# A change to a kernel

A Trainium2 kernel in raw Bass. Each change is traced through the code before it is run; then its result is given, and at the end why.

## The inputs

The reference program's inputs, by name, type and shape:

~~~text
x: float32 [8, 256, 288]
cond_1152: float32 [8, 288]
L0_cond_w_qkv: float32 [288, 864]
L0_cond_b_qkv: float32 [864]
L0_cond_w_proj: float32 [288, 288]
L0_cond_b_proj: float32 [288]
L0_cond_w_fc1: float32 [288, 1152]
L0_cond_b_fc1: float32 [1152]
L0_cond_w_fc2: float32 [1152, 288]
L0_cond_b_fc2: float32 [288]
L0_cond_w_ada: float32 [288, 1728]
L0_cond_b_ada: float32 [1728]
L1_cond_P: float32 [288, 64]
L1_cond_W: float32 [2016, 288]
L1_cond_b: float32 [2016]
~~~

## The kernel

This version passes the check below. Parts that the changes do not touch are left out, as marked.

~~~python
from contextlib import ExitStack
import numpy as np
import concourse.bass as bass
from concourse import mybir
B, N, D = 8, 256, 288
H = 16
HD = D // H
HID = 4 * D
R = 64
P128 = 128
KB, KP = 3, 96
NT = N // P128
FT = HID // P128
HG, GH = 4, 4
HEADS = [6, 5, 5]
STACK = 4 * HD
TAYLOR = 10
PER_SAMPLE_SQ = 3
SQUARINGS = (B - 1) * PER_SAMPLE_SQ
QR_STEPS = R // B
# ... lines 21 to 26 stand in the diff
CHUNKS = TRI_AT[-1] // WCHUNK
FACTOR_ROUNDS = 13
Q4 = B // 2
# ... lines 30 to 36 left out
def build(nc, t):
# ... lines 38 to 40 left out
    with ctx:
        def sb(name, shape, dt=f32, where=ctx):
            return where.enter_context(nc.sbuf_tensor(name, shape, dt))
        def sem(name):
            return ctx.enter_context(nc.semaphore(name))
        ident = sb("ident", [P128, P128])
# ... lines 47 to 49 left out
        wfc2_hi, wfc2_lo = sb("wfc2_hi", [P128, FT, D], f32r), sb("wfc2_lo", [P128, FT, D], f32r)
# ... lines 51 to 53 left out
        bfc1 = sb("bfc1", [P128, FT])
        bfc2 = sb("bfc2", [P128, D])
# ... lines 56 to 61 stand in the diff
        ones = sb("ones", [P128, R])
        eye2 = sb("eye2", [P128, R])
        striu = sb("striu", [R, R])
        bada = sb("bada", [KP, len(MOD) * KB])
        As, X, XT = (sb(n, [P128, Q4, R]) for n in ("As", "X", "XT"))
        keep = sb("keep", [P128, Q4, R], i32)
        norm1, scl = sb("norm1", [P128, Q4]), sb("scl", [P128, Q4])
        fi = sb("fi", [P128, SQUARINGS, Q4], i32)
# ... lines 70 to 76 stand in the diff
        G = sb("G", [R, R])
        small = sb("small", [R, 12])
# ... lines 79 to 82 left out
        raw_fc2 = sb("raw_fc2", [P128, FT, D], f32, setup_ctx)
        setup_ctx.close()
        q_st = sb("q_st", [P128, H, N], f32r)
# ... lines 86 to 96 left out
        xb = sb("xb", [P128, NT, D])
# ... lines 98 to 109 left out
        nm_hi, nm_lo = sb("nm_hi", [H, N], f32r), sb("nm_lo", [H, N], f32r)
# ... lines 111 to 118 left out
        UhT = late[0:R, 512:512 + D]
        Uh = late[0:KP, 832:832 + KB * R].rearrange("p (a j) -> p a j", a=KB)
        Gm, L, LT, ET, UT1, Xq = (o_nrm[0:R].rearrange("p g n -> p (g n)")[:, k * R:(k + 1) * R] for k in range(6))
# ... lines 122 to 124 left out
        x_back = q_st[:].bitcast(f32).rearrange("p h n -> p (h n)")
        x_fin = [x_back[:, n * NT * D:(n + 1) * NT * D].rearrange("p (t d) -> p t d", t=NT) for n in range(B - 1)] + [xb]
        y_sb = (xa, xn)
        v_sb = (o_raw[0:B, 0, :], o_raw[0:B, 1, :], gated[0:B, 0, 0:N], gated[0:B, 1, 0:N])
        bank = ctx.enter_context(nc.psum_tensor("bank", [P128, 8, 512], f32))
        gate_dram = nc.dram_tensor("gate_scratch", (B, 2 * D), f32).ap()
        v_dram = nc.dram_tensor("v_scratch", (B, TRI_AT[-1]), f32).ap()
        x3_dram = nc.dram_tensor("x3_scratch", (B, P128, NT, D), f32).ap()
# ... lines 133 to 139 stand in the diff
        st_pe prob_out pv_pe o_out sums_pe inv_out bc_pe nrm_out proj_pe gated1 x2_out
        gb2_out x2b_out fc1_pe gelu_out ghi_out glo_out fc2k_pe gated2 x3_out
        fin_in t3_pe x3t_out x3t_rest z_pe z_out rot_pe y_out"""
        S = {n: sem(n) for n in names.split()}
        y_stored = [sem(f"y_stored{i}") for i in range(2)]
# ... lines 145 to 151 stand in the diff
        def _(sp):
            def load(dst, src, s):
                sp.dma_start(dst, src).then_inc(s, 16)
            load(scond[:], t["condT"], S["cond_in"])
            load(wada[:, :, 0:2 * D], t["w_ada"][:, :, 0:2 * D], S["wada_in"])
            load(bada[:], t["b_ada"], S["wada_in"])
            load(xa[:], t["x"][0], S["xa_in"])
            load(ident[:], t["ident"], S["ident_in"])
            load(raw_qkv[:], t["w_qkv"], S["qkv_in"])
            load(wada[:, :, 2 * D:6 * D], t["w_ada"][:, :, 2 * D:6 * D], S["wada_rest"])
            load(gates[:], t["b_gate"], S["wada_rest"])
            load(raw_fc1[:], t["w_fc1"], S["fc1_in"])
            load(bqk[:], t["b_qk"], S["bias_in"])
# ... lines 165 to 170 stand in the diff
                load(wskew[:, c % 3], t["w_skew"][:, :, c * WCHUNK:(c + 1) * WCHUNK], wskew_in[c % 3])
            for c in range(3):
                skew_load(c)
            load(sel[:], t["sel"], S["consts"])
            load(thr[:], t["thr"], S["consts"])
            load(bskew[:], t["b_skew"], S["consts"])
            load(eye2[:], t["eye2"], S["consts"])
            load(striu[:], t["striu"], S["consts"])
            load(bv[:], t["b_v"].partition_broadcast(P128), S["bias_in"])
            load(bfc1[:], t["b_fc1"], S["bias_in"])
# ... lines 181 to 188 stand in the diff
            load(gate_bc[:], gate_dram[0, :].partition_broadcast(P128), S["gate_in"])
            sp.wait_ge(S["ones_set"], 1)
            sp.wait_ge(S["setup_done"], 1)
            load(k_st[STACK:STACK + 2, :, :].bitcast(f32), ones_r[:].bitcast(f32).unsqueeze(1).to_broadcast([2, H, N]),
                 S["ones_in"])
            def stack(n):
                at_least(sp, S["st_pe"], n * 8)
                for i in range(6):
                    h0, nh = sum(HEADS[:i // 2]), HEADS[i // 2]
                    dst = (q_st, k_st)[i % 2]
                    for low in range(2):
                        sp.wait_ge(S["qk_lo_out" if low else "qk_hi_out"], n * 6 + i + 1)
                        src = (qk_hi, qk_lo)[low]
                        for r in ((2 * low, 2 * low + 1) if i % 2 == 0 else (low, low + 2)):
# ... lines 203 to 210 stand in the diff
                sp.dma_start(xa[:], t["x"][n]).then_inc(S["xa_in"], 16)
            def x3_to_scratch(n):
                sp.wait_ge(S["x3_out"], (n + 1) * NT)
                sp.dma_start(x3_dram[n], xb[:]).then_inc(S["x3_stored"], 16)
            def next_xb(n):
                sp.dma_start(gate_bc[:], gate_dram[bass.ds(n, 1), :].rearrange("o d -> (o d)")
                             .partition_broadcast(P128)).then_inc(S["gate_in"], 16)
                sp.wait_ge(S["x3_stored"], n * 16)
                sp.dma_start(xb[:], t["x"][n]).then_inc(S["xb_in"], 16)
# ... lines 220 to 232 left out
            sp.wait_ge(S["st_pe"], B * 8)
            for n in range(B - 1):
                load(x_fin[n], x3_dram[n], S["fin_in"])
            for n in range(B):
                sp.wait_ge(S["y_out"], (n + 1) * NT)
                load(t["y"][n], y_sb[n % 2][:], y_stored[n % 2])
            for u in range(2):
                sp.wait_ge(y_stored[u], 16 * B // 2)
        @block.tensor
        def _(pe):
# ... lines 243 to 285 left out
            def exp_round(k):
                if k == 0:
                    pe.wait_ge(S["skew_out"], 1)
                    last = turned(6, XT)
                else:
                    pe.wait_ge(S["exp_out"], k)
                    if k == 1:
                        last = halves(lambda p: bank[p, 6, 0:Q4 * R], lambda p: ones[p, :],
                                      lambda p: X[p].rearrange("p b j -> p (b j)"))
                    elif k < EXP_ROUNDS - 1:
                        last = per_sample(6, 0, As, X)
                    else:
                        last = turned(6, X)
                last.then_inc(S["exp_pe"], 1)
            def square(s):
                by_register(pe, S["exp_out"], s + EXP_ROUNDS, S["passed_pe"])
                per_sample(6, 0, XT, X)
                per_sample(6, Q4 * R, X, XT).then_inc(S["exp_pe"], 1)
# ... lines 304 to 309 stand in the diff
                    for kb in range(KB):
                        last = pe.transpose(bank[0:KP, 6, kb * R:(kb + 1) * R], UhT[:, kb * KP:(kb + 1) * KP],
                                            ident[0:R, 0:R])
# ... lines 313 to 315 left out
                elif k == 2:
                    last = pe.transpose(bank[0:R, 6, 0:R], L, ident[0:R, 0:R])
# ... lines 318 to 335 left out
                last.then_inc(S["fac_pe"], 1)
# ... lines 337 to 346 left out
            def qk(n, i):
                if i == 0:
                    pe.wait_ge(S["h1_out"], (n + 1) * KB)
                h0, nh = sum(HEADS[:i // 2]), HEADS[i // 2]
                c = i % 2 * D + h0 * HD
                if i >= 4:
                    pe.wait_ge(S["qk_lo_out"], n * 6 + i - 3)
                for kb in range(KB):
                    last = mm3(bank[0:nh * HD, 2 + i % 4, 0:N],
                               (wqkv_hi[:, kb, c:c + nh * HD], wqkv_lo[:, kb, c:c + nh * HD]),
                               (h1_hi[:, kb, :], h1_lo[:, kb, :]), kb == 0, kb == KB - 1)
                last.then_inc(S["qk_pe"], 1)
# ... lines 359 to 365 left out
            def max_scores(n, h):
                i = 0 if h < HEADS[0] else (1 if h < HEADS[0] + HEADS[1] else 2)
                if h in (0, HEADS[0], HEADS[0] + HEADS[1]):
                    pe.wait_ge(stack_in[2 * i], (n + 1) * 64)
                    pe.wait_ge(stack_in[2 * i + 1], (n + 1) * 64)
                if h >= 2:
                    pe.wait_ge(S["max_out"], n * H + h - 1)
                for tt in range(NT):
                    last = mm(bank[:, 4 + h % 2, tt * N:(tt + 1) * N], q_st[0:STACK, h, tt * P128:(tt + 1) * P128],
                              k_st[0:STACK, h, :], True, True)
# ... lines 376 to 382 stand in the diff
            def scores(n, i):
                if i == 0:
                    pe.wait_ge(S["nm_in"], (n + 1) * 32)
# ... lines 386 to 388 left out
                for hh in range(2):
                    for tt in range(NT):
                        last = mm(bank[:, 2 + i % 2 * 2 + hh, tt * N:(tt + 1) * N],
                                  k_st[:, 2 * i + hh, tt * P128:(tt + 1) * P128], q_st[0:STACK + 2, 2 * i + hh, :], True, True)
                last.then_inc(S["st_pe"], 1)
            def pv(n, g):
                pe.wait_ge(S["prob_out"], n * 8 + 2 * g + 2)
                if g == 0:
# ... lines 397 to 403 stand in the diff
                    for j in range(GH):
                        h = GH * g + j
# ... lines 406 to 428 left out
            def t2(n):
                pe.wait_ge(S["xn2"], (n + 1) * NT)
                transpose_rows(4, xn, S["t2_pe"])
            def fc1(n, j):
                if j == 0:
                    pe.wait_ge(S["h2_out"], (n + 1) * KB)
                if j >= 2:
                    pe.wait_ge(S["gelu_out"], n * FT + j - 1)
# ... lines 437 to 441 left out
            def fc2(n, k):
                pe.wait_ge(S["glo_out"], n * FT + k + 1)
# ... lines 444 to 448 left out
            def attention(n, last_attention):
                scores(n, 0)
                scores(n, 1)
                qr(n, 5, 7)
                scores(n, 2)
                scores(n, 3)
                pv(n, 0)
                scores(n, 4)
                scores(n, 5)
                sums(n, 0)
                pe.wait_ge(S["v_out"], (n + 1) * NT)
                at_least(pe, S["x3_out"], n * NT)
                qr(n, 6, 1)
                pv(n, 1)
# ... lines 463 to 469 stand in the diff
                pv(n, 2)
                spread(n, 1)
                if not last_attention:
                    pe.wait_ge(S["h32_1"], (n + 2) * KB)
                qr(n, 7, 1)
                sums(n, 2)
# ... lines 476 to 488 stand in the diff
                    qk(n, k)
                pe.wait_ge(S["qk_lo_out"], n * 6 + 4)
                t2(i)
                qr(n, 1, 7)
                pe.wait_ge(S["x2_out"], (i + 1) * NT)
                v(n)
# ... lines 495 to 505 stand in the diff
                        max_scores(n, h)
                    if j in (1, 3, 5):
                        qr(n, 2 + j // 2, 7)
                    if j in (2, 4, 6):
                        square(i * PER_SAMPLE_SQ + (j // 2 - 1))
                fc2(i, FT - 2)
                fc2(i, FT - 1)
                attention(n, last_attention)
# ... lines 514 to 523 left out
            for c in range(CHUNKS):
                skew(c)
            pe.wait_ge(S["v_copied"], CHUNKS)
# ... lines 527 to 553 stand in the diff
                step(i, False)
# ... lines 555 to 561 stand in the diff
            pe.wait_ge(S["x2_out"], (n + 1) * NT)
            for j in range(1, FT):
# ... lines 564 to 567 left out
            factor(FT - 1)
            fc2(n, FT - 2)
# ... lines 570 to 591 left out
            pe.wait_ge(S["fac_out"], FACTOR_ROUNDS + 1)
# ... lines 593 to 603 left out
        def _(act):
            def split(raw, hi, arrived, done):
                act.wait_ge(S[arrived], 16)
                act.activation(hi[:], raw[:], ACT.Copy).then_inc(S[done], 1)
            def h1(n):
                for kb in range(KB):
                    act.wait_ge(S["h32_1"], n * KB + (kb + 1))
                    act.activation(h1_hi[:, kb, :], h32[:, kb, :], ACT.Copy).then_inc(S["hhi1"], 1)
            def qk(n, tiles=range(6)):
                for i in tiles:
                    nh = HEADS[i // 2]
                    act.wait_ge(S["qk_pe"], n * 6 + i + 1)
# ... lines 616 to 621 stand in the diff
                    act.activation(h2_hi[:, kb, :], h32[:, kb, :], ACT.Copy).then_inc(S["hhi2"], 1)
            def exp(n, i):
                act.wait_ge(S["st_pe"], n * 8 + i + 1)
                at_least(act, S["pv_pe"], n * HG + i // 2 - 1 if i >= 4 else n * HG)
                act.activation(probs[:, i % 4].rearrange("p h t n -> p (h t n)"),
                               bank[:, 2 + i % 2 * 2:4 + i % 2 * 2, :].rearrange("p h n -> p (h n)"),
                               ACT.Exp, scale=float(HD) ** -0.5).then_inc(S["prob_out"], 1)
            def o_copy(n, g):
                act.wait_ge(S["pv_pe"], n * HG + g + 1)
# ... lines 631 to 640 stand in the diff
                exp(n, 7)
# ... lines 642 to 649 stand in the diff
                        act.wait_ge(S["fc2k_pe"], n * FT + j - 2)
                    act.activation(g32[:, j % NG, :], bank[:, 2 + j % 2, 0:N], ACT.Gelu_apprx_tanh,
# ... lines 652 to 662 stand in the diff
            h1(0)
            split(raw_fc1, wfc1_hi, "fc1_in", "hi_fc1")
            split(raw_fc2, wfc2_hi, "fc2_in", "hi_fc2")
            for c in range(CHUNKS):
                act.wait_ge(S["skew_pe"], c + 1)
                if c >= 4:
                    act.wait_ge(v_stored[c % 4], c // 4 * 16)
                act.activation(v_sb[c % 4], bank[0:B, 6 + c % 2, 0:WCHUNK], ACT.Copy).then_inc(S["v_copied"], 1)
                act.wait_ge(S["v_copied"], c + 1)
# ... lines 672 to 692 stand in the diff
                    act.wait_ge(S["z_pe"], n - 1)
                act.activation(x3T[n % 2][:, 2, :], bank[0:KP, 2 * (n % 2) + 1, 0:N], ACT.Copy).then_inc(S["x3t_rest"], 1)
            x3_turned(0)
            x3_turned(1)
            for n in range(B):
# ... lines 698 to 700 left out
                act.activation(z_sb[n % 2], bank[0:R, 4 + n % 2, 0:N], ACT.Copy).then_inc(S["z_out"], 1)
# ... lines 702 to 704 left out
        def _(pool):
            def rstd_of(w, n, mv_sem, eps_sem, out_sem):
                by_register(pool, mv_sem, (n + 1) * NT, S["passed_pool"])
                pool.tensor_scalar(rstd[:, w, :], mv[:, w, :, 1], LN_EPS, None, ALU.add).then_inc(eps_sem, 1)
# ... lines 709 to 711 left out
            def root(n, k):
                pool.wait_ge(S["norm_out"], n * QR_STEPS + (k + 1))
                pool.tensor_tensor(small[:, 0:1], small[:, 1:2], power[0:R, 1:2],
                                   ALU.pow).then_inc(S["root_out"], 1)
            def x2_bias(n):
                pool.wait_ge(S["gate_in"], (n + 1) * 16)
                pool.tensor_tensor(gb2[:], gate_bc[:, D:2 * D], bfc2[:], ALU.mult).then_inc(S["gb2_out"], 1)
                pool.wait_ge(S["gb2_out"], n + 1)
                pool.wait_ge(S["xn2"], (n + 1) * NT)
                pool.tensor_tensor(xb[:], xb[:], gb2[:].unsqueeze(1).to_broadcast([P128, NT, D]),
                                   ALU.add).then_inc(S["x2b_out"], 1)
            def g_low(n, j):
                pool.wait_ge(S["ghi_out"], n * FT + j + 1)
                pool.tensor_tensor(g_lo[:, j % NG, :], g32[:, j % NG, :], g_hi[:, j % NG, :].bitcast(f32),
                                   ALU.subtract).then_inc(S["glo_out"], 1)
            def attention(n, last_attention):
                if not last_attention:
                    rstd_of(0, n + 1, S["mv1"], S["eps1"], S["rstd1"])
                for k in range(5, 8):
                    root(n, k)
            def step(i, last_attention):
                n = i + 1
                root(n, 0)
                rstd_of(1, i, S["mv2"], S["eps2"], S["rstd2"])
                root(n, 1)
                x2_bias(i)
                for j in range(FT):
                    g_low(i, j)
                    if j in (1, 3, 5):
# ... lines 741 to 747 stand in the diff
            pool.wait_ge(S["pool_set"], 1)
            rstd_of(0, 0, S["mv1"], S["eps1"], S["rstd1"])
            for k in range(5):
                root(0, k)
            attention(0, False)
# ... lines 753 to 760 left out
        def _(dve):
            links = [0]
            def link(ins):
                links[0] += 1
                ins.then_inc(S["link"], 1)
                dve.wait_ge(S["link"], links[0])
            def split_low(raw, hi, lo, done, out):
                dve.wait_ge(S[done], 1)
                dve.tensor_tensor(lo[:], raw[:], hi[:].bitcast(f32), ALU.subtract).then_inc(S[out], 1)
# ... lines 770 to 772 left out
            def skew_bias():
                dve.wait_ge(S["xt_in"], R // TRI * 2 * 16)
                dve.tensor_tensor(XT[:], XT[:], bskew[:].unsqueeze(1).to_broadcast([P128, Q4, R]),
                                  ALU.add).then_inc(S["skew_out"], 1)
                dve.wait_ge(S["skew_out"], 1)
            def exp_round(k):
                dve.wait_ge(S["exp_pe"], k + 1)
                if k == 0:
                    link(dve.tensor_tensor(As[:], XT[:], matrices(6), ALU.subtract))
                    last = dve.scalar_tensor_tensor(X[:], As[:], -1.0, As[:], ALU.mult, ALU.max)
                elif k == 1:
                    thr_q = thr[:].unsqueeze(1).to_broadcast([P128, Q4, SQUARINGS])
                    link(dve.tensor_reduce(norm1[:], matrices(6), AX.X, ALU.max))
                    link(dve.tensor_tensor(flags, norm1[:].unsqueeze(2).to_broadcast([P128, Q4, SQUARINGS]), thr_q,
                                           ALU.is_gt))
                    link(dve.tensor_copy(fi[:], flags.rearrange("p q k -> p k q")))
                    link(dve.tensor_tensor(flags, flags, thr_q, ALU.mult))
                    link(dve.tensor_reduce(scl[:], flags, AX.X, ALU.add))
                    link(dve.tensor_scalar(scl[:], scl[:], 1.0, None, ALU.add))
                    link(dve.reciprocal(scl[:], scl[:]))
                    link(dve.tensor_tensor(As[:], As[:], scl[:].unsqueeze(2).to_broadcast([P128, Q4, R]), ALU.mult))
                    last = dve.scalar_tensor_tensor(X[:], As[:], 1.0 / TAYLOR, eye_q, ALU.mult, ALU.add)
                elif k < EXP_ROUNDS - 1:
                    last = dve.scalar_tensor_tensor(X[:], matrices(6), -1.0 / (TAYLOR + 1 - k), eye_q, ALU.mult, ALU.add)
                else:
                    last = dve.tensor_copy(XT[:], matrices(6))
                last.then_inc(S["exp_out"], 1)
            def square(s):
                dve.wait_ge(S["exp_out"], s + EXP_ROUNDS)
                dve.tensor_copy(keep[:], fi[:, bass.ds(s, 1), :].rearrange("p o q -> p (o q)").unsqueeze(2)
                                .to_broadcast([P128, Q4, R])).then_inc(S["keep_out"], 1)
                dve.wait_ge(S["keep_out"], s + 1)
# ... lines 805 to 826 stand in the diff
                dve.wait_ge(S["root_out"], n * QR_STEPS + (k + 1))
                qlink(n, k, 2, dve.scalar_tensor_tensor(gb, hs, 2.0, small[:, 0:1], ALU.mult, ALU.mult))
                dve.scalar_tensor_tensor(den, u_j[:, jcol], gb, norm2, ALU.mult, ALU.add)
                qlink(n, k, 3, dve.scalar_tensor_tensor(w_j, PT[0:R, jcol], gb, s_j, ALU.mult, ALU.add))
                dve.tensor_tensor(u_j[:, jcol], u_j[:, jcol], gb, ALU.add)
# ... lines 832 to 846 stand in the diff
                dve.wait_ge(S["fac_pe"], k + 1)
                if k == 0:
                    last = dve.tensor_copy(Uh.rearrange("p a j -> p (a j)"), bank[0:KP, 6, 0:KB * R])
                elif k == 1:
                    link(dve.tensor_copy(Gm, bank[0:R, 6, 0:R]))
                    link(dve.tensor_tensor(Xq, Gm, eye1, ALU.mult))
                    link(dve.tensor_reduce(dcol[:, 0:1], Xq, AX.X, ALU.add))
                    link(dve.tensor_scalar(dcol[:, 0:1], dcol[:, 0:1], 0.5, None, ALU.mult))
# ... lines 855 to 878 left out
                last.then_inc(S["fac_out"], 1)
# ... lines 880 to 889 left out
            def norm_apply(n, w, x, rstd_sem, out_sem):
                dve.wait_ge(rstd_sem, n + 1)
                for tt in range(NT):
                    dve.tensor_scalar(xn[:, tt, :], x[:, tt, :], mv[:, w, tt, 0:1], rstd[:, w, tt:tt + 1],
                                      ALU.subtract, ALU.mult).then_inc(out_sem, 1)
            def h32_of(n, kb, bk, m, out_sem):
                col = bass.ds(n, 1)
                dve.tensor_scalar(h32[:, kb, :], bank[0:KP, bk + kb // 2, kb % 2 * N:kb % 2 * N + N],
                                  mod[:, (m + 1) * KB + kb, col], mod[:, m * KB + kb, col],
                                  ALU.mult, ALU.add).then_inc(out_sem, 1)
# ... lines 900 to 903 left out
            def h1_low(n):
                for kb in range(KB):
                    dve.wait_ge(S["hhi1"], n * KB + kb + 1)
                    dve.tensor_tensor(h1_lo[:, kb, :], h32[:, kb, :], h1_hi[:, kb, :].bitcast(f32),
                                      ALU.subtract).then_inc(S["h1_out"], 1)
# ... lines 909 to 912 left out
            def h2_low(n):
                for kb in range(KB):
                    dve.wait_ge(S["hhi2"], n * KB + kb + 1)
                    dve.tensor_tensor(h2_lo[:, kb, :], h32[:, kb, :], h2_hi[:, kb, :].bitcast(f32),
                                      ALU.subtract).then_inc(S["h2_out"], 1)
            def qk_low(n, i):
                nh = HEADS[i // 2]
                dve.wait_ge(S["qk_hi_out"], n * 6 + i + 1)
                dve.scalar_tensor_tensor(qk_lo[0:nh * HD, i, :], bank[0:nh * HD, 2 + i % 4, 0:N],
                                         bqk[0:nh * HD, i:i + 1], qk_hi[0:nh * HD, i, :].bitcast(f32),
                                         ALU.add, ALU.subtract).then_inc(S["qk_lo_out"], 1)
            def v_out(n):
                for tt in range(NT):
                    dve.wait_ge(S["v_pe"], n * NT + tt + 1)
                    dve.tensor_tensor(v_aug[:, tt, :, 0:HD], bank[:, tt, 0:D].rearrange("p (h d) -> p h d", d=HD),
                                      bv[:].rearrange("p (h d) -> p h d", d=HD), ALU.add).then_inc(S["v_out"], 1)
            def row_max(n, h):
                dve.wait_ge(S["max_pe"], n * H + h + 1)
                dve.tensor_reduce(rowmax[:, :, h], bank[:, 4 + h % 2, :].rearrange("p (t m) -> p t m", t=NT),
                                  AX.X, ALU.max).then_inc(S["max_out"], 1)
            def neg_max(n):
                dve.wait_ge(S["maxt_pe"], n + 1)
                at_least(dve, S["nm_in"], n * 32)
                dve.tensor_scalar(nm_hi[:], bank[0:H, 7, 0:N], -1.0, None, ALU.mult).then_inc(S["nmhi_out"], 1)
                dve.wait_ge(S["nmhi_out"], n + 1)
                dve.scalar_tensor_tensor(nm_lo[:], bank[0:H, 7, 0:N], -1.0, nm_hi[:].bitcast(f32), ALU.mult,
                                         ALU.subtract).then_inc(S["nm_out"], 1)
# ... lines 940 to 943 left out
            def normalize(n, g):
                dve.wait_ge(S["bc_pe"], n * HG + (g + 1))
                dve.tensor_tensor(o_nrm[:, g, :], o_raw[:, g % 2, :], bank[:, 6 + g % 2, N:2 * N],
                                  ALU.mult).then_inc(S["nrm_out"], 1)
            def x2(n):
                dve.wait_ge(S["gate_in"], (n + 1) * 16)
                dve.wait_ge(S["xb_in"], (n + 1) * 16)
                for tt in range(NT):
                    dve.wait_ge(S["proj_pe"], n * NT + tt + 1)
                    dve.tensor_tensor(gated[:, tt, :], bank[:, tt, 0:D], gate_bc[:, 0:D], ALU.mult).then_inc(S["gated1"], 1)
                for tt in range(NT):
                    dve.wait_ge(S["gated1"], n * NT + tt + 1)
                    dve.tensor_tensor(xb[:, tt, :], xb[:, tt, :], gated[:, tt, :], ALU.add).then_inc(S["x2_out"], 1)
            def x3(n):
                dve.wait_ge(S["fc2k_pe"], (n + 1) * FT)
                dve.wait_ge(S["x2b_out"], n + 1)
                for tt in range(NT):
                    dve.tensor_tensor(gated[:, tt, :], bank[:, tt, 0:D], gate_bc[:, D:2 * D], ALU.mult).then_inc(S["gated2"], 1)
                for tt in range(NT):
                    dve.wait_ge(S["gated2"], n * NT + tt + 1)
                    dve.tensor_tensor(xb[:, tt, :], xb[:, tt, :], gated[:, tt, :], ALU.add).then_inc(S["x3_out"], 1)
            def attention(n, last_attention):
                if not last_attention:
                    norm_stats(n + 1, 0, xa, S["stat1"], S["mv1"])
                    norm_apply(n + 1, 0, xa, S["rstd1"], S["xn1"])
                qr_first(n, 5, 7)
                qr_second(n, 5)
                inverse(n, 0)
                qr_first(n, 6, 1)
                normalize(n, 0)
                qr_second(n, 6)
                if not last_attention:
                    h1(n + 1)
                inverse(n, 1)
                normalize(n, 1)
                if not last_attention:
                    h1_low(n + 1)
                qr_first(n, 7, 1)
                inverse(n, 2)
                normalize(n, 2)
                inverse(n, 3)
            def step(i, last_attention):
                n = i + 1
                normalize(i, 3)
                qr_second(i, 7)
# ... lines 989 to 1014 stand in the diff
            dve.memset(ones_r[:].bitcast(f32), 1.0).then_inc(S["ones_set"], 1)
            norm_stats(0, 0, xa, S["stat1"], S["mv1"])
            def modulation(m0, done):
                dve.wait_ge(S[done], 1)
                rows = slice(m0 * KB, (m0 + 2) * KB)
                link(dve.tensor_tensor(mod[:, rows, :],
# ... lines 1021 to 1034 left out
            dve.tensor_tensor(gates[:].rearrange("p (g d) -> p g d", g=2), bank[0:B, 4:6, 0:D],
                              gates[:].rearrange("p (g d) -> p g d", g=2), ALU.add).then_inc(S["gates_out"], 1)
            split_low(raw_fc1, wfc1_hi, wfc1_lo, "hi_fc1", "split_out")
            dve.wait_ge(S["consts"], 16 * N_CONSTS)
            dve.wait_ge(S["ident_in"], 16)
            dve.wait_ge(S["pool_set"], 1)
            dve.tensor_copy(e_j[:], ident[0:KP, 0:1]).then_inc(S["pivot_out"], 1)
            split_low(raw_fc2, wfc2_hi, wfc2_lo, "hi_fc2", "split_out")
            dve.wait_ge(S["split_out"], 2)
            dve.memset(v_aug[:], 1.0).then_inc(S["setup_done"], 1)
            dve.wait_ge(S["setup_done"], 1)
            dve.wait_ge(S["bias_in"], 16 * 5)
            qk_low(0, 0)
            qk_low(0, 1)
# ... lines 1049 to 1074 stand in the diff
                step(i, False)
            step(B - 2, True)
            n = B - 1
            normalize(n, 3)
            qr_second(n, 7)
            x2(n)
            norm_stats(n, 1, xb, S["stat2"], S["mv2"])
            norm_apply(n, 1, xb, S["rstd2"], S["xn2"])
# ... lines 1083 to 1096 left out
            for n in range(B):
                if n + 2 < B:
                    x3_turned(n + 2)
                for tt in range(NT):
# ... lines 1101 to 1103 left out
                    dve.tensor_tensor(y_sb[n % 2][:, tt, :], x_fin[n][:, tt, :], bank[:, 6 + tt, 0:D],
                                      ALU.add).then_inc(S["y_out"], 1)
def layouts(a):
# ... lines 1107 to 1119 left out
    for qk in range(2):
# ... lines 1121 to 1147 left out
    b = np.zeros((R, R), f)
    b[iu, ju] = np.asarray(a["L1_cond_b"])
    o["b_skew"] = np.concatenate([b, b])
    o["ident"] = np.eye(P128, dtype=f)
    sel = np.zeros((P128, P128), f)
    for m in range(P128):
        sel[m // 32 * 32 + HD, m] = 1
    o["sel"] = sel
# ... lines 1156 to 1161 stand in the diff
    import concourse.bacc as bacc
    from concourse.bass_utils import run_bass_kernel_spmd
# ... lines 1164 to 1171 left out
~~~

## The check

Each version is built for the chip and then run in the instruction-level simulator with its race detector on. The run must end, and the outputs must be finite and agree with the reference within bounds. A version can fail by a data race, a semaphore race, a deadlock, NaN or inf, wrong values, a read of memory that it has not written, or a refusal by the build. The simulator fills memory that was never written with NaN and refuses most reads of bytes that still belong to an earlier tile.

## Change 1, to the kernel above

~~~diff
--- before.py
+++ after.py
@@ -21,6 +21,7 @@
 LN_EPS = 1e-6
 KIND = {"shift_a": 0, "scale_a": 1, "gate_a": 2, "shift_f": 3, "scale_f": 4, "gate_f": 5}
 MOD = ["shift_a", "scale_a", "shift_f", "scale_f"]
+FIRST_MAX_HEADS = [(), (0, 1), (2, 3), (4,), (5, 6), (7,), (8, 9), (10,), (11, 12), (13,), (14,), (15,)]
 TRI = 16
 TRI_AT = [sum(TRI * (R - TRI * m) for m in range(k)) for k in range(R // TRI + 1)]
 WCHUNK = 256
@@ -56,6 +57,7 @@
         mod = sb("mod", [KP, len(MOD) * KB, B])
         scond = sb("scond", [KP, KB, B])
         ones_r = sb("ones_r", [2, N], f32r)
+        warm = sb("warm", [1, 1])
         power = sb("power", [P128, 2])
         bskew = sb("bskew", [P128, R])
         thr = sb("thr", [P128, SQUARINGS])
@@ -70,7 +72,7 @@
         flags = keep[:].bitcast(f32).rearrange("p q r -> p (q r)")[:, 0:Q4 * SQUARINGS]\
             .rearrange("p (q k) -> p q k", q=Q4)
         PT = sb("PT", [KP, D])
-        from_j = sb("from_j", [R, D])
+        upto = sb("upto", [R, R])
         below = sb("below", [R, R])
         e_j = sb("e_j", [KP, 1])
         u_j, products = sb("u_j", [R, D]), sb("products", [R, 2, D])
@@ -133,7 +135,7 @@
         names = """consts ident_in wada_in wada_rest cond_in bias_in p_in qkv_in fc1_in fc2_in
         silu ada_pe gates_pe ada_out gates_out gates_stored hi_qkv hi_fc1 hi_fc2 lo_qkv split_out adab_pe adab_out ones_set ones_in pool_set
         link setup_done skew_pe v_copied xt_zero xt_in skew_out exp_pe exp_out exp_small keep_out passed passed_pe passed_pool
-        pivot_out row_pe u_out norm_out root_out qr_link refl_out fac_pe fac_out
+        pivot_out row_pe u_out norm_out s_out root_out qr_link refl_out fac_pe fac_out
         xa_in xb_in x3_stored gate_in
         stat1 stat2 mv1 mv2 eps1 eps2 rstd1 rstd2 xn1 xn2 t1_pe t2_pe h32_1 h32_2 hhi1 hhi2 h1_out h2_out
         qk_pe qk_hi_out qk_lo_out v_pe v_out max_pe max_out maxt_pe nmhi_out nm_out nm_in
@@ -145,7 +147,7 @@
         v_stored = [sem(f"v_stored{i}") for i in range(4)]
         stack_in = [sem(f"stack_in{i}") for i in range(6)]
         wskew_in = [sem(f"wskew_in{i}") for i in range(3)]
-        N_CONSTS = 7
+        N_CONSTS = 8
         EXP_ROUNDS = TAYLOR + 2
         block = ctx.enter_context(nc.Block())
         @block.sync
@@ -165,6 +167,7 @@
             load(raw_fc2[:], t["w_fc2"], S["fc2_in"])
             load(PT[:], t["PT"], S["consts"])
             load(below[:], t["below"], S["consts"])
+            load(upto[:], t["upto"], S["consts"])
             def skew_load(c):
                 if c >= 3:
                     sp.wait_ge(S["skew_pe"], c - 2)
@@ -181,8 +184,20 @@
             load(bfc2[:], t["b_fc2"].partition_broadcast(P128), S["bias_in"])
             load(wproj[:], t["w_proj"], S["bias_in"])
             load(xb[:], t["x"][0], S["xb_in"])
+            def triangle_load(m):
+                for c in range(TRI_AT[m] // WCHUNK, TRI_AT[m + 1] // WCHUNK):
+                    sp.wait_ge(v_stored[c % 4], (c // 4 + 1) * 16)
+                for f in range(2):
+                    load(XT[f * R + m * TRI:f * R + (m + 1) * TRI, :, m * TRI:R],
+                         v_dram[f * Q4:(f + 1) * Q4, TRI_AT[m]:TRI_AT[m + 1]].rearrange("q (i j) -> i q j", i=TRI),
+                         S["xt_in"])
             for c in range(3, CHUNKS):
                 skew_load(c)
+                if c == CHUNKS - 3:
+                    sp.wait_ge(S["xt_zero"], 1)
+                    triangle_load(0)
+            for m in range(1, R // TRI):
+                triangle_load(m)
             sp.wait_ge(S["gates_out"], 1)
             load(gate_dram, gates[:], S["gates_stored"])
             sp.wait_ge(S["gates_stored"], 16)
@@ -203,8 +218,9 @@
                             sp.dma_start(dst[r * HD:(r + 1) * HD, h0:h0 + nh, :].bitcast(f32),
                                          src[0:nh * HD, i, :].bitcast(f32)).then_inc(stack_in[i], 16)
             def negmax(n):
+                sp.wait_ge(S["nmhi_out"], n + 1)
+                sp.dma_start(q_st[STACK:STACK + 1, :, :].bitcast(f32), nm_hi[:].bitcast(f32)).then_inc(S["nm_in"], 16)
                 sp.wait_ge(S["nm_out"], n + 1)
-                sp.dma_start(q_st[STACK:STACK + 1, :, :].bitcast(f32), nm_hi[:].bitcast(f32)).then_inc(S["nm_in"], 16)
                 sp.dma_start(q_st[STACK + 1:STACK + 2, :, :].bitcast(f32), nm_lo[:].bitcast(f32)).then_inc(S["nm_in"], 16)
             def next_xa(n):
                 sp.wait_ge(S["xn1"], n * NT)
@@ -304,6 +320,9 @@
             def qr(n, k, bk):
                 pe.wait_ge(S["pivot_out"], n * QR_STEPS + (k + 1))
                 mm(bank[0:R, bk, 0:D], e_j[:].to_broadcast([KP, R]), PT[:], True, True).then_inc(S["row_pe"], 1)
+            def row_used(n, k):
+                pe.wait_ge(S["norm_out"], n * QR_STEPS + k)
+                pe.wait_ge(S["s_out"], n * QR_STEPS + k)
             def factor(k):
                 pe.wait_ge(S["fac_out"], k + 1)
                 if k == 0:
@@ -376,7 +395,7 @@
                 last.then_inc(S["max_pe"], 1)
             def max_transpose(n):
                 pe.wait_ge(S["max_out"], (n + 1) * H)
-                pe.wait_ge(S["u_out"], n * QR_STEPS + 5)
+                row_used(n, 5)
                 for tt in range(NT):
                     last = pe.transpose(bank[0:H, 7, tt * P128:(tt + 1) * P128], rowmax[:, tt, :], ident[:])
                 last.then_inc(S["maxt_pe"], 1)
@@ -397,7 +416,7 @@
                     pe.wait_ge(S["v_out"], (n + 1) * NT)
                     pe.wait_ge(S["nm_out"], n + 1)
                 if g == 1:
-                    pe.wait_ge(S["u_out"], n * QR_STEPS + 6)
+                    row_used(n, 6)
                 if g >= 2:
                     pe.wait_ge(S["nrm_out"], n * HG + g - 1)
                 for tt in range(NT):
@@ -463,7 +482,7 @@
                 spread(n, 0)
                 scores(n, 6)
                 if not last_attention:
-                    pe.wait_ge(S["u_out"], n * QR_STEPS + 7)
+                    row_used(n, 7)
                     t1(n + 1)
                 scores(n, 7)
                 sums(n, 1)
@@ -476,13 +495,13 @@
                 pv(n, 3)
                 spread(n, 2)
                 sums(n, 3)
-            MAX_HEADS = [(), (0, 1), (2, 3), (4, 5), (6, 7), (8, 9), (10, 11, 12), (13, 14, 15), ()]
+            MAX_HEADS = [(), (0, 1), (2, 3, 4), (5, 6), (7, 8, 9), (10, 11), (12, 13), (14, 15), ()]
             def step(i, last_attention):
                 n = i + 1
                 qk(n, 0)
                 spread(i, 3)
                 qk(n, 1)
-                pe.wait_ge(S["u_out"], n * QR_STEPS)
+                row_used(n, 0)
                 proj(i)
                 qr(n, 0, 7)
                 for k in range(2, 6):
@@ -495,11 +514,11 @@
                 pe.wait_ge(S["qk_lo_out"], n * 6 + 6)
                 fc1(i, 0)
                 for j in range(1, FT):
+                    if j == FT - 1:
+                        max_transpose(n)
                     fc1(i, j)
                     if j == 2:
                         pe.wait_ge(S["v_out"], (n + 1) * NT)
-                    if j == FT - 1:
-                        max_transpose(n)
                     if j >= 2:
                         fc2(i, j - 2)
                     for h in MAX_HEADS[j]:
@@ -527,27 +546,19 @@
             qk(0, 0)
             qk(0, 1)
             qr(0, 0, 7)
-            qk(0, 2)
-            qk(0, 3)
+            for k in range(2, 6):
+                qk(0, k)
             pe.wait_ge(S["pool_set"], 1)
             exp_round(0)
-            qk(0, 4)
-            exp_round(1)
-            qk(0, 5)
-            exp_round(2)
-            qr(0, 1, 7)
-            exp_round(3)
             v(0)
-            for k in range(2, 5):
-                exp_round(2 + k)
-                qr(0, k, 7)
-            exp_round(7)
             pe.wait_ge(S["qk_lo_out"], 6)
             pe.wait_ge(S["setup_done"], 1)
-            for h in range(H):
-                max_scores(0, h)
-                if h < EXP_ROUNDS - 8:
-                    exp_round(8 + h)
+            for k in range(1, EXP_ROUNDS):
+                exp_round(k)
+                if k in (3, 5, 7, 9):
+                    qr(0, k // 2, 7)
+                for h in FIRST_MAX_HEADS[k]:
+                    max_scores(0, h)
             max_transpose(0)
             attention(0, False)
             with pe.Fori(0, B - 2) as i:
@@ -555,7 +566,7 @@
             step(B - 2, True)
             n = B - 1
             spread(n, 3)
-            pe.wait_ge(S["u_out"], R)
+            row_used(B, 0)
             proj(n)
             t2(n)
             fc1(n, 0)
@@ -616,6 +627,11 @@
                     at_least(act, stack_in[i], n * 64)
                     act.activation(qk_hi[0:nh * HD, i, :], bank[0:nh * HD, 2 + i % 4, 0:N], ACT.Identity,
                                    bias=bqk[0:nh * HD, i:i + 1]).then_inc(S["qk_hi_out"], 1)
+            def pivot_row(n, k, bk):
+                act.wait_ge(S["row_pe"], n * QR_STEPS + (k + 1))
+                act.activation(u_j[:], bank[0:R, bk, 0:D], ACT.Copy).then_inc(S["u_out"], 1)
+                act.activation(products[:, 0, :], bank[0:R, bk, 0:D], ACT.Square,
+                               accum_out=small[:, 1:2]).then_inc(S["norm_out"], 1)
             def h2(n):
                 for kb in range(KB):
                     act.wait_ge(S["h32_2"], n * KB + kb + 1)
@@ -631,10 +647,13 @@
                 at_least(act, S["nrm_out"], n * HG + g - 1 if g >= 1 else n * HG)
                 act.activation(o_raw[:, g % 2, :], bank[:, 6 + g % 2, 0:N], ACT.Copy).then_inc(S["o_out"], 1)
             def attention(n, last_attention):
-                for i in range(4):
+                exp(n, 0)
+                pivot_row(n, 5, 7)
+                for i in range(1, 4):
                     exp(n, i)
                 o_copy(n, 0)
                 exp(n, 4)
+                pivot_row(n, 6, 1)
                 exp(n, 5)
                 o_copy(n, 1)
                 exp(n, 6)
@@ -642,8 +661,9 @@
                 if not last_attention:
                     h1(n + 1)
                 o_copy(n, 2)
+                pivot_row(n, 7, 1)
                 o_copy(n, 3)
-            def gelu(n):
+            def gelu(n, following):
                 for j in range(FT):
                     act.wait_ge(S["fc1_pe"], n * FT + j + 1)
                     if j >= NG:
@@ -652,11 +672,18 @@
                                    bias=bfc1[:, j:j + 1]).then_inc(S["gelu_out"], 1)
                     act.wait_ge(S["gelu_out"], n * FT + j + 1)
                     act.activation(g_hi[:, j % NG, :], g32[:, j % NG, :], ACT.Copy).then_inc(S["ghi_out"], 1)
+                    if following is not None and j in (1, 3, 5):
+                        pivot_row(following, 2 + j // 2, 7)
             def step(i, last_attention):
-                qk(i + 1)
+                n = i + 1
+                qk(n, range(2))
+                pivot_row(n, 0, 7)
+                qk(n, range(2, 6))
                 h2(i)
-                gelu(i)
-                attention(i + 1, last_attention)
+                pivot_row(n, 1, 7)
+                gelu(i, n)
+                act.activation(warm[:], power[0:1, 0:1], ACT.Exp)
+                attention(n, last_attention)
             act.wait_ge(S["cond_in"], 16)
             act.activation(scond[:], scond[:], ACT.Silu).then_inc(S["silu"], 1)
             split(raw_qkv, wqkv_hi, "qkv_in", "hi_qkv")
@@ -672,21 +699,16 @@
                 act.dma_start(v_dram[:, c * WCHUNK:(c + 1) * WCHUNK], v_sb[c % 4]).then_inc(v_stored[c % 4], 16)
             act.wait_ge(S["bias_in"], 16 * 5)
             qk(0, range(2))
-            for i in range(4):
-                act.wait_ge(v_stored[i], len(range(i, CHUNKS, 4)) * 16)
-            act.wait_ge(S["xt_zero"], 1)
-            for m in range(R // TRI):
-                for f in range(2):
-                    act.dma_start(XT[f * R + m * TRI:f * R + (m + 1) * TRI, :, m * TRI:R],
-                                  v_dram[f * Q4:(f + 1) * Q4, TRI_AT[m]:TRI_AT[m + 1]]
-                                  .rearrange("q (i j) -> i q j", i=TRI)).then_inc(S["xt_in"], 16)
+            pivot_row(0, 0, 7)
             qk(0, range(2, 6))
+            for k in range(1, 5):
+                pivot_row(0, k, 7)
             attention(0, False)
             with act.Fori(0, B - 2) as i:
                 step(i, False)
             step(B - 2, True)
             h2(B - 1)
-            gelu(B - 1)
+            gelu(B - 1, None)
             def x3_turned(n):
                 act.wait_ge(S["t3_pe"], n + 1)
                 if n >= 2:
@@ -741,7 +763,6 @@
                         root(n, 2 + j // 2)
                 attention(n, last_attention)
             pool.memset(ones[:], 1.0)
-            pool.memset(from_j[:], 1.0)
             pool.memset(XT[:], 0.0).then_inc(S["xt_zero"], 1)
             pool.memset(power[:, 0:1], -0.5)
             pool.memset(power[:, 1:2], 0.5).then_inc(S["pool_set"], 1)
@@ -805,22 +826,18 @@
                 by_register(dve, S["exp_pe"], s + (EXP_ROUNDS + 1), S["passed"])
                 dve.copy_predicated(X[:], keep[:], matrices(6))
                 dve.copy_predicated(XT[:], keep[:], matrices(6, Q4 * R)).then_inc(S["exp_out"], 1)
-            LINKS = 5
+            LINKS = 6
             norm2, s_j, hs, w_j, den, inv, c_j = (small[:, c:c + 1] for c in range(1, 8))
             def qlink(n, k, at, ins):
                 ins.then_inc(S["qr_link"], 1)
                 dve.wait_ge(S["qr_link"], n * (QR_STEPS * LINKS) + (k * LINKS + at))
             def qr_first(n, k, bk):
-                jcol = bass.ds(n * QR_STEPS + k, 1)
                 dve.wait_ge(S["row_pe"], n * QR_STEPS + (k + 1))
-                dve.tensor_tensor(u_j[:], bank[0:R, bk, 0:D], from_j[:],
-                                  ALU.mult).then_inc(S["u_out"], 1)
+                dve.scalar_tensor_tensor(products[:, 1, :], PT[0:R, :], 1.0, bank[0:R, bk, 0:D], ALU.mult, ALU.mult,
+                                         accum_out=s_j).then_inc(S["s_out"], 1)
                 dve.wait_ge(S["u_out"], n * QR_STEPS + (k + 1))
-                dve.tensor_copy(from_j[:, jcol], ident[0:R, P128 - 1:P128])
-                dve.scalar_tensor_tensor(products[:, 0, :], u_j[:], 1.0, u_j[:], ALU.mult, ALU.mult,
-                                         accum_out=norm2).then_inc(S["norm_out"], 1)
-                dve.scalar_tensor_tensor(products[:, 1, :], PT[0:R, :], 1.0, u_j[:], ALU.mult, ALU.mult, accum_out=s_j)
-                qlink(n, k, 1, dve.tensor_scalar(hs, u_j[:, jcol], 0.0, 0.5, ALU.is_ge, ALU.subtract))
+                qlink(n, k, 1, dve.tensor_scalar(hs, u_j[:, bass.ds(n * QR_STEPS + k, 1)], 0.0, 0.5, ALU.is_ge,
+                                                 ALU.subtract))
             def qr_second(n, k):
                 jcol = bass.ds(n * QR_STEPS + k, 1)
                 gb = G[:, jcol]
@@ -832,15 +849,13 @@
                 qlink(n, k, 4, dve.reciprocal(inv, den))
                 qlink(n, k, 5, dve.scalar_tensor_tensor(c_j, w_j, inv, below[:, jcol], ALU.mult, ALU.mult))
                 dve.tensor_copy(e_j[:], ident[0:KP, bass.ds(n * QR_STEPS + (k + 1), 1)])
-                dve.scalar_tensor_tensor(PT[0:R, :], u_j[:], c_j, PT[0:R, :], ALU.mult,
-                                         ALU.add).then_inc(S["pivot_out"], 1)
+                qlink(n, k, 6, dve.scalar_tensor_tensor(PT[0:R, :], u_j[:], c_j, PT[0:R, :], ALU.mult, ALU.add))
+                dve.tensor_tensor(PT[0:R, jcol], PT[0:R, jcol], upto[:, jcol], ALU.mult).then_inc(S["pivot_out"], 1)
             eye1 = ident[0:R, 0:R]
             def reflectors():
                 dve.wait_ge(S["pivot_out"], R + 1)
-                dve.tensor_copy(UhT[:, R:D], PT[0:R, R:D])
-                link(dve.tensor_tensor(Gm, PT[0:R, 0:R], G[:], ALU.add))
-                link(dve.tensor_tensor(Gm, Gm, eye1, ALU.mult))
-                link(dve.tensor_tensor(UhT[:, 0:R], PT[0:R, 0:R], striu[:], ALU.mult))
+                link(dve.tensor_copy(UhT, PT[0:R, :]))
+                link(dve.tensor_tensor(Gm, G[:], eye1, ALU.mult))
                 dve.tensor_tensor(UhT[:, 0:R], UhT[:, 0:R], Gm, ALU.add).then_inc(S["fac_out"], 1)
                 dve.wait_ge(S["fac_out"], 1)
             def factor(k):
@@ -989,26 +1004,27 @@
                 qk_low(n, 0)
                 qk_low(n, 1)
                 x2(i)
-                qr_first(n, 0, 7)
                 norm_stats(i, 1, xb, S["stat2"], S["mv2"])
                 qk_low(n, 2)
+                qr_first(n, 0, 7)
+                norm_apply(i, 1, xb, S["rstd2"], S["xn2"])
+                qk_low(n, 3)
                 qr_second(n, 0)
-                norm_apply(i, 1, xb, S["rstd2"], S["xn2"])
-                for k in range(3, 6):
-                    qk_low(n, k)
+                qk_low(n, 4)
+                qk_low(n, 5)
                 h2(i)
+                h2_low(i)
                 qr_first(n, 1, 7)
-                h2_low(i)
                 v_out(n)
                 qr_second(n, 1)
                 for h in range(H):
                     row_max(n, h)
-                    if h in (1, 5, 9):
-                        qr_first(n, 2 + h // 4, 7)
-                    if h in (2, 6, 10):
-                        qr_second(n, 2 + h // 4)
-                    if h in (3, 7, 12):
-                        square(i * PER_SAMPLE_SQ + (h // 4 if h < 12 else 2))
+                    if h in (1, 6, 11):
+                        qr_first(n, 2 + h // 5, 7)
+                    if h in (3, 8, 12):
+                        qr_second(n, 2 + h // 5)
+                    if h in (4, 9, 13):
+                        square(i * PER_SAMPLE_SQ + h // 5)
                 neg_max(n)
                 x3(i)
                 attention(n, last_attention)
@@ -1049,26 +1065,19 @@
             qr_first(0, 0, 7)
             qk_low(0, 2)
             qr_second(0, 0)
-            qk_low(0, 3)
+            for k in range(3, 6):
+                qk_low(0, k)
             skew_bias()
             exp_round(0)
-            qk_low(0, 4)
-            exp_round(1)
-            qk_low(0, 5)
-            exp_round(2)
-            qr_first(0, 1, 7)
-            exp_round(3)
-            qr_second(0, 1)
             v_out(0)
-            for k in range(2, 5):
-                exp_round(2 + k)
-                qr_first(0, k, 7)
-                qr_second(0, k)
-            exp_round(7)
-            for h in range(H):
-                row_max(0, h)
-                if h < EXP_ROUNDS - 8:
-                    exp_round(8 + h)
+            for k in range(1, EXP_ROUNDS):
+                exp_round(k)
+                if k in (3, 5, 7, 9):
+                    qr_first(0, k // 2, 7)
+                if k in (4, 6, 8, 10):
+                    qr_second(0, k // 2 - 1)
+                for h in FIRST_MAX_HEADS[k]:
+                    row_max(0, h)
             neg_max(0)
             attention(0, False)
             with dve.Fori(0, B - 2) as i:
@@ -1156,6 +1165,7 @@
     o["striu"] = np.triu(np.ones((R, R), f), 1)
     o["eye2"] = np.concatenate([np.eye(R, dtype=f), np.eye(R, dtype=f)])
     o["below"] = -np.tril(np.ones((R, R), f), -1)
+    o["upto"] = np.triu(np.ones((R, R), f))
     o["thr"] = np.tile((2.0 ** np.arange(SQUARINGS)).astype(f), (P128, 1))
     return o
 def kernel(**inputs):
~~~

### Trace

1. The diff in order.
 - Constants: `FIRST_MAX_HEADS` (12 entries) and `N_CONSTS` 7 to 8.
 - Buffers: `warm` is new, `upto` [64,64] replaces `from_j` [64,288]. Semaphore `s_out` is new.
 - SP: loads `upto`; `triangle_load` issues the XT loads; `negmax` sends `nm_hi` after `nmhi_out`.
 - PE: `row_used` replaces the `u_out` waits; head tables, the place of `max_transpose`, and the first-sample order change.
 - ACT: `pivot_row` writes `u_j`, `products[:, 0, :]`, `small[:, 1:2]`; a dummy Exp is added; the v_stored waits and XT DMAs go.
 - Pool: the `from_j` memset goes.
 - DVE: `qr_first`, `qr_second` (LINKS 6), `reflectors` and the step order change. Host: `upto`.

2. Constants. The loads on `consts` are PT, below, upto, sel, thr, bskew, eye2, striu: eight, so 16*8 = 128 is the exact total. DVE waits for it before the first `pivot_out`, and PE's first read of PT waits `pivot_out`. The first `upto` read is later on DVE. Space shrinks: 1152 bytes leave per partition, 256 plus a small pad enter.

3. Triangle loads. `TRI_AT` is 0, 1024, 1792, 2304, 2560, so CHUNKS is 10 and the bands use chunks 0-3, 4-6, 7-8 and 9. Band 0 waits v_stored[0..3] >= 16; band 1 [0..2] >= 32; band 2 [3] >= 32 and [0] >= 48; band 3 [1] >= 48. Could chunk 4 help meet the 16 of chunk 0? ACT issues chunk 4 only after `v_stored[c % 4], c // 4 * 16`, i.e. 16, so each value has one meaning. Eight loads give `xt_in` 128, which `skew_bias` wants. The zero fill is ordered by `xt_zero`. SP pauses after skew_load(7); chunks 0-3 need only loads 0-3, and all five bias loads precede, so no cycle.

4. The removed ACT waits also protected `v_sb`, which aliases `o_raw` and `gated`. Could o_copy(0,0) overwrite a chunk that is still being stored? SP has waited for the last user of every slot (chunks 8, 9, 6, 7) before the last XT load. `xt_in` gates `skew_bias`, whose `skew_out` gates PE's exp_round(0), ahead of scores and pv. ACT's o_copy waits `pv_pe`. The chain closes it, and `gated` is written still later.

5. Arithmetic of the mask. Formerly `from_j` zeroed columns below j of the pivot row. Now, after step j, `PT[0:R, jcol]` is multiplied by `upto[:, jcol]`, 1 for rows <= j and 0 under. At j=0 nothing needs masking; row 1 at j=1 has column 0 zero; row 63 has columns 0..62 zero. `c_j` is zero for rows <= j by `below`, so finished rows keep their values. Norm and dot product equal the old ones for rows > j. In `reflectors`, PT's left part is already upper triangular with its diagonal, and diag(G) is added. The earlier striu form plus PT and G diagonal gives the same matrix.

6. Links inside DVE. Positions 1..6 occur once per k, values n*48 + k*6 + at. The PT update is link 6, waited before the in-place column multiply, which carries `pivot_out`. `s_j` has no direct wait, but hs follows it on DVE's strict FIFO and link 1 waits for hs; the read of `s_j` comes after link 2. `u_j` is read only after `u_out`.

7. Cross-engine hazards of `pivot_row`. ACT overwrites `u_j` and norm2 for k+1 after `row_pe`, which PE gives after `pivot_out`, the end of DVE's use for k. Pool reads norm2 after `norm_out`; DVE reads it after `root_out`, which follows. `products` halves belong to separate engines. The stt has one PSUM input, `bank[0:R, bk, 0:D]`, and PT in SBUF, which is legal.

8. Bank reuse. `row_used(n, k)` waits both readers' counts: norm_out covers the Copy ahead of it on ACT's FIFO. max_transpose (k=5), pv 1 (6), t1 (7) and proj (0 of the next) match the rows in banks 7, 7, 1 and 1. The next qr is covered through `pivot_out`.

9. Do the two readers of one row collide? ACT's Copy and Square and DVE's stt all start after the same `row_pe`, on bank 7 or 1, partitions 0-63, and no semaphore separates them. The Trainium skill's page on PSUM says that even two reads of one bank and quadrant raise PSUM_COLLISION on the chip. As memory accesses they do not change data, so an ordinary race rule needs a write. The check is made in the simulator, and whether it treats read against read as a conflict is not settled by the printed lines. This stays open.

10. First sample order. PE and DVE both run exp k, then the row at 3,5,7,9 (rows 1..4), then heads; the 12 entries name heads 0..15 once. DVE's seconds at 4,6,8,10 give rows 1..4. PE at k=5 needs pivot_out 3, made by DVE at k=4. ACT runs rows 1..4 after its qk tiles, and Pool roots 0..4 match. v(0) now follows PE's `skew_out` wait, and DVE's v_out follows exp_round(0). No cycle.

11. Step order. PE's heads end at 1,4,6,9,11,13,15 for j=1..7. Rows at j=1,3,5 sit after heads 1,6,11; DVE uses h=1,6,11 with 2+h//5 = 2,3,4. Seconds at 3,8,12 give the same. Squares after 4,9,13 match DVE with h//5 = 0,1,2. ACT's rows follow gelu j=1,3,5 and Pool's roots follow g_low 1,3,5; PE's fc1(1), fc1(3), fc1(5) are issued before those rows. max_transpose at j=8 needs head 15, issued at j=7. Norm: Pool's root(n,0) precedes rstd_of and needs no DVE work from norm_apply on, so DVE's norm_apply is served.

12. Attention order. ACT: exp0, row 5, exp1..3, o_copy0, exp4, row 6, later o_copy2, row 7, o_copy3. PE's qr 5 precedes scores 2; qr 6 follows scores 5, which needs exp3 only; qr 7 follows pv 2, which feeds o_copy2. Each row's ACT wait is met by PE work not needing later ACT work.

13. Rest. nm_hi leaves early, yet scores wait for 32 per sample on `nm_in`, so both halves. The dummy Exp reads `power`, set by Pool; ACT is behind pool_set through pivot_out and row_pe. Nobody reads `warm`, and exp(-0.5) is finite.

14. Weighing: counts, orders and values hold. The riskiest new access is the double read of the pivot row; its writer is closed by `row_used` and `pivot_out`, while read against read is unordered. The forecast is a pass, with a bank conflict as the main remaining risk.

Verdict before the run: it passes the check (chance of passing: 75 in 100).

### Result

The version failed with a data race.

~~~text
PsumBankConflict: PSUM bank conflict (core 0): Activation READ(bank) and the earlier DVE READ(bank) both use PSUM bank 7, partitions 0-31, and nothing orders them: the earlier instruction is DVE instruction #26 and engine Activation is only synchronized with DVE instructions through #21.
Prior Instruction I-3178 : DVE TensorScalarPtr wait:S[row_pe]>=1 out=[dt.float32@products_set+288:[[576, 64], [1, 288]], dt.float32@small_set+2:[[12, 64], [1, 1]]] in=[dt.float32@PT_set:[[288, 64], [1, 288]], 1, dt.float32@bank_set+3584:[[4096, 64], [1, 288]]] op0=AluOpType.mult reverse0=False op1=AluOpType.mult reverse1=False apply_transpose=False is_tensor_scalar_addr=False is_scalar_tensor_tensor=True is_tensor_tensor_scan=False negate_second_output=False  update:S[s_out]++1
Current Instruction I-2398 : ACT Activation wait:S[row_pe]>=1 out=[dt.float32@u_j_set:[[288, 64], [1, 288]]] in=[dt.float32@bank_set+3584:[[4096, 64], [1, 288]], 0, 1, 0] func=ActivationFunctionType.Copy  update:S[u_out]++1
  F
~~~

## Trying a fix

Step 9 left this open, and the message decides it: Activation's Copy (I-2398) and DVE's product (I-3178) both read bank 7, partitions 0-31, after only `row_pe` >= 1. A repair that leaves these reads in PSUM must order both ACT reads against DVE's; `norm_out` follows the Copy and the Square, in every row.

~~~diff
--- before.py
+++ after.py
@@ -833,5 +833,5 @@
                 dve.wait_ge(S["qr_link"], n * (QR_STEPS * LINKS) + (k * LINKS + at))
             def qr_first(n, k, bk):
-                dve.wait_ge(S["row_pe"], n * QR_STEPS + (k + 1))
+                dve.wait_ge(S["norm_out"], n * QR_STEPS + (k + 1))
                 dve.scalar_tensor_tensor(products[:, 1, :], PT[0:R, :], 1.0, bank[0:R, bk, 0:D], ALU.mult, ALU.mult,
                                          accum_out=s_j).then_inc(S["s_out"], 1)
~~~

DVE's read now starts after ACT's Copy and Square, and ACT's own `row_pe` wait carries the order after PE's write. Rows in banks 7 and 1 share the helper, and `row_used` still holds PE back. DVE already waited for `u_out` here, and `norm_out` follows at once on ACT, so no cycle is added. The main risk is a second fault in the reordered step or attention that this early stop hid. Chance of passing: 82 in 100.

The patched version passed the check.

The check passes, so it finds no second fault behind the first one; the patched version was not run on a chip. The patch cures the fault: DVE's PSUM read now follows both ACT reads. It gives up the overlap of DVE's dot product with ACT's Copy and Square. The other order, with a wait on `s_out` ahead of the Copy in `pivot_row`, would deadlock in `step`: DVE runs `qk_low(n, 2)` before `qr_first(n, 0, 7)`, and it waits there for a tile that ACT makes only after `pivot_row(n, 0, 7)`.

## Why change 1 failed

The rule that decides the case is the one on the Trainium skill's page on PSUM: two engines may not use one bank and 32-partition quadrant at once, reads against reads included.

Before the change each pivot row had one reader in PSUM, DVE's multiply by `from_j`. The later products took the row from `u_j` in SBUF.

A chip is at risk too, if the two reads overlap in time: that page measured `PSUM_COLLISION` and wrong data for colliding readers. This kernel on a chip was not run.

The trace in hindsight. Step 9 found the exact pair and quoted the right rule, then set it aside: "As memory accesses they do not change data, so an ordinary race rule needs a write." The page it had just cited gives a stricter rule for PSUM, under which a ScalarE read and a VectorE read of one bank and quadrant conflict when they overlap in time, and then mostly return wrong data. So the step should have closed as a fault. Step 14 then forecast a pass over a pair that it had itself called unordered.

The missing order could be read from the print. Each engine's last wait before its first read of the row is on the same `row_pe` count, and DVE waits `u_out` only after its own read. Even that wait, placed earlier, would have covered the Copy alone and left the Square beside DVE's read; the patched version waits `norm_out`, which covers both.

The recounted chunk bands, link values and head tables in steps 3, 6, 10 and 11 hold.

To carry over. When a change gives a second engine a read in a PSUM bank and quadrant that another engine uses, look for a wait or a chain of waits that orders the two accesses, because unordered reads by different engines conflict there just as a write would.
